# A change to a kernel

A Trainium2 kernel in Tile for eight cores. Each change is traced through the code before it is run; then its result is given, and at the end why.

## The inputs

From the reference program:

~~~python
kernel_name = 'mk_adj_resnorm_d1_adj_512_66fe6e'
~~~

The reference program's inputs, by name, type and shape, before any split over the cores:

~~~text
x: bfloat16 [128, 128, 512]
adj: bfloat16 [128, 128, 128]
L0_gnn_W1: bfloat16 [1024, 512]
L0_gnn_b1: bfloat16 [1024]
L0_gnn_gamma: bfloat16 [1024]
L0_gnn_beta: bfloat16 [1024]
L0_gnn_W2: bfloat16 [512, 1024]
L0_gnn_b2: bfloat16 [512]
~~~

## The kernel

This version passes the check below.

~~~python
import numpy as np
from concourse import bass, mybir
from concourse.libnrt import PhysicalAddress, get_dma_mask_from_physical, logical_to_physical_core_id
N_CORES = 8
G = 16
C = 128
D = 512
HID = 1024
HT = HID // 128
DK = D // 128
GROUPS = [2] * 7 + [1, 1]
SENDS = [(2 * k, 2, 0, 512) for k in range(5)] + [(g, 1, 0, 512) for g in range(10, 15)] + [
    (15, 1, 0, 256), (15, 1, 256, 256)]
N_DRAM = 4
EPS = 1e-5
FLT_MIN = 1.1754943508222875e-38
def input_shard_spec():
    m = ("core_a", "core_b", "hbm")
    return {
        "x": (m, None, None),
        "adj": (m, None, None),
        "L0_gnn_W2": (m, None),
    }
def kernel(tc, ins, outs):
    nc = tc.nc
    bf = mybir.dt.bfloat16
    f32 = mybir.dt.float32
    AF = mybir.ActivationFunctionType
    OP = mybir.AluOpType
    AX = mybir.AxisListType
    ET = mybir.EngineType
    x, adj = ins["x"], ins["adj"]
    w1, w2 = ins["L0_gnn_W1"], ins["L0_gnn_W2"]
    b1, b2 = ins["L0_gnn_b1"], ins["L0_gnn_b2"]
    gamma, beta = ins["L0_gnn_gamma"], ins["L0_gnn_beta"]
    out = outs[0]
    recv_dram = [nc.dram_tensor(f"recv_d{k}", (7, SENDS[k][1], C, D), bf) for k in range(N_DRAM)]
    from contextlib import ExitStack
    with ExitStack() as es:
        P = lambda name, bufs=1: es.enter_context(tc.sbuf_pool(name=name, bufs=bufs))
        const = P("const")
        recvp = P("recvp")
        ap_ = P("ap", 2)
        axp = P("axp", 2)
        rtp = P("rtp", 2)
        r2p = P("r2p", 2)
        xpp = P("xpp", 2)
        tp = P("tp", 3)
        zp = P("zp", 3)
        resp = P("resp", 3)
        smp = P("smp", 3)
        PS = lambda name, bufs: es.enter_context(tc.psum_pool(name=name, bufs=bufs))
        ps_u = PS("ps_u", 2)
        ps_z = PS("ps_z", 2)
        ps_y = PS("ps_y", 1)
        ps_p = PS("ps_p", 2)
        ps_s = PS("ps_s", 1)
        recv = [None] * N_DRAM + [
            recvp.tile([128, 7, SENDS[k][1], SENDS[k][3]], bf, name=f"recv{k}") for k in range(N_DRAM, len(SENDS))
        ]
        xt = const.tile([128, G, D], bf, name="xt")
        adjt = const.tile([128, 4, 512], bf, name="adjt")
        wb = const.tile([128, 4, 128], bf, name="wb")
        w1n = const.tile([128, 8, 512], bf, name="w1n")
        w1T = const.tile([128, 8, 4, 128], bf, name="w1T")
        w2n = const.tile([64, HID], bf, name="w2n")
        vecs = const.tile([24, 128], bf, name="vecs")
        vcol = const.tile([128, 24], f32, name="vcol")
        vcolb = const.tile([128, 24], bf, name="vcolb")
        b2n = const.tile([128, D], bf, name="b2n")
        b2h = const.tile([128, D], bf, name="b2h")
        gall = const.tile([128, 8, 576], bf, name="gall")
        ident = const.tile([128, 128], bf, name="ident")
        ident2 = const.tile([128, 128], bf, name="ident2")
        ones = const.tile([128, 128], bf, name="ones")
        ind = const.tile([128, 4], bf, name="ind")
        epst = const.tile([128, 1], f32, name="epst")
        AT = const.tile([128, G, 128], bf, name="AT")
        def load_adj(q):
            nc.sync.dma_start(out=adjt[:, q, :], in_=adj[4 * q:4 * q + 4].rearrange("g (p i) e -> (g p) (i e)", i=4))
        def load_wb(q0, q1):
            src = adj[:, 0, :].rearrange("(q g) e -> g q e", g=4)[:, q0:q1, :].unsqueeze(1).to_broadcast(
                [4, 32, q1 - q0, 128])
            nc.sync.dma_start(out=wb[:, q0:q1, :], in_=src)
        def load_w1(c):
            nc.sync.dma_start(out=w1n[:, 2 * c:2 * c + 2, :],
                              in_=w1[256 * c:256 * c + 256, :].rearrange("(t p) d -> p t d", p=128))
        def load_x(eng, g0, n):
            eng.dma_start(out=xt[:, g0:g0 + n, :], in_=x[g0:g0 + n].rearrange("g c d -> c g d"))
        es2 = ExitStack()
        es2.enter_context(tc.manual_schedule())
        load_adj(0)
        load_wb(0, 1)
        load_w1(0)
        load_x(nc.sync, 0, 2)
        load_w1(1)
        nc.sync.dma_start(out=w2n[:], in_=w2[:, :])
        load_w1(2)
        load_w1(3)
        load_x(nc.sync, 2, 2)
        load_adj(1)
        load_wb(1, 2)
        nc.sync.dma_start(out=b2n[:], in_=b2[:].unsqueeze(0).to_broadcast([128, D]))
        for q in (2, 3):
            load_adj(q)
            load_wb(q, q + 1)
        nc.vector.memset(ones[:], 1.0)
        nc.gpsimd.affine_select(
            out=ident[:], in_=ones[:], compare_op=OP.is_equal, fill=0.0, base=0,
            pattern=[[-1, 128]], channel_multiplier=1)
        nc.vector.memset(epst[:], EPS)
        for i, v in enumerate((b1, gamma, beta)):
            nc.gpsimd.dma_start(out=vecs[8 * i:8 * i + 8, :], in_=v[:].rearrange("(t p) -> t p", p=128))
        nc.gpsimd.affine_select(
            out=ident2[:], in_=ones[:], compare_op=OP.is_equal, fill=0.0, base=0,
            pattern=[[-1, 128]], channel_multiplier=1)
        nc.gpsimd.tensor_scalar(out=ident2[:], in0=ident2[:], scalar1=2.0, scalar2=None, op0=OP.mult)
        nc.vector.memset(ind[:], 0.0)
        for g in range(4):
            nc.vector.memset(ind[32 * g:32 * g + 32, g:g + 1], 1.0)
        warm = smp.tile([128, 1], f32, name="warm")
        nc.scalar.activation(warm[:], epst[:], AF.Sqrt)
        groups = [list(range(8))]
        shared = [gall[:]] + [r[:] for r in recv if r is not None] + [r[:] for r in recv_dram]
        n_steps = len(GROUPS)
        starts = [sum(GROUPS[:k]) for k in range(n_steps)]
        with tc.collective(replica_groups=groups, shared_outs=shared, sems=1 + len(SENDS)) as cc:
            def a_pre(q):
                H = ap_.tile([128, 4, 128], bf, name="H")
                a = adjt[:, q, :].rearrange("k (i e) -> k i e", i=4)
                nc.vector.tensor_scalar(out=H[:], in0=a, scalar1=0.0, scalar2=None, op0=OP.not_equal)
                prod = ap_.tile([128, 4, 128], bf, name="prod")
                dsum = smp.tile([128, 4], f32, name="dsum")
                for i in range(4):
                    nc.vector.scalar_tensor_tensor(out=prod[:, i, :], in0=a[:, i, :], scalar=0.0, in1=wb[:, q, :],
                                                   op0=OP.not_equal, op1=OP.mult, accum_out=dsum[:, i:i + 1])
                dn = smp.tile([128, 4], f32, name="dn")
                nc.vector.tensor_scalar(out=dn[:], in0=dsum[:], scalar1=FLT_MIN, scalar2=None, op0=OP.max)
                nc.vector.reciprocal(dn[:], dn[:])
                nc.vector.scalar_tensor_tensor(out=dn[:], in0=dsum[:], scalar=0.0, in1=dn[:],
                                               op0=OP.is_gt, op1=OP.mult)
                Hd = ap_.tile([128, 4, 128], bf, name="Hd")
                for i in range(4):
                    nc.vector.tensor_scalar(out=Hd[:, i, :], in0=H[:, i, :], scalar1=dn[:, i:i + 1], scalar2=None,
                                            op0=OP.mult)
                return H, Hd
            def a_t1(H):
                pdeg = ps_s.tile([128, 4], f32, name="sp")
                for i in range(4):
                    nc.tensor.matmul(pdeg[:], lhsT=H[:, i, :], rhs=ind[:], start=(i == 0), stop=(i == 3))
                bi = smp.tile([128, 4], f32, name="bi")
                nc.vector.tensor_scalar(out=bi[:], in0=pdeg[:], scalar1=1.0, scalar2=None, op0=OP.max)
                nc.vector.reciprocal(bi[:], bi[:])
                pT = ps_p.tile([128, 2, 4, 128], bf, name="pp")
                for i in range(4):
                    nc.tensor.transpose(pT[:, 0, i, :], H[:, i, :], ident[:])
                htb = ap_.tile([128, 512], bf, name="htb")
                nc.scalar.copy(htb[:].rearrange("e (k i) -> e i k", i=4), pT[:, 0])
                return pT, htb, bi
            def a_t2(Hd, pT, bi, halves=1):
                for i in range(4):
                    nc.tensor.transpose(pT[:, 1, i, :], Hd[:, i, :], ident[:])
                hts = ap_.tile([128, 512], bf, name="hts")
                w = 4 // halves
                for h in range(halves):
                    gsl = slice(h * w, h * w + w)
                    nc.vector.tensor_tensor(
                        out=hts[:].rearrange("e (g p i) -> e i g p", g=4, i=4)[:, :, gsl],
                        in0=pT[:, 1].rearrange("e i (g p) -> e i g p", g=4)[:, :, gsl],
                        in1=bi[:, gsl].unsqueeze(1).unsqueeze(3).to_broadcast([128, 4, w, 32]), op=OP.mult)
                return hts
            def a_s(q, htb, hts, g0=0, g1=4):
                pS = ps_p.tile([128, g1 - g0, 128], f32, name="pp")
                for g in range(g0, g1):
                    cs = slice(128 * g, 128 * g + 128)
                    nc.tensor.matmul(pS[:, g - g0, :], lhsT=htb[:, cs], rhs=hts[:, cs], start=True, stop=True)
                nc.scalar.copy(AT[:, 4 * q + g0:4 * q + g1, :], pS[:])
            def w1_chunk(c, pool, name, engs):
                pw = pool.tile([128, 2, 4, 128], bf, name=name)
                for t in range(2):
                    for dk in range(DK):
                        nc.tensor.transpose(pw[:, t, dk, :], w1n[:, 2 * c + t, dk * 128:(dk + 1) * 128], ident[:])
                if engs == "a":
                    nc.scalar.copy(w1T[:, 2 * c:2 * c + 2], pw[:])
                else:
                    nc.vector.tensor_copy(w1T[:, 2 * c:2 * c + 2], pw[:])
            def build_ax(g0, n, engs):
                ax = axp.tile([128, DK, n, 128], bf, name="ax")
                for j in range(n):
                    px = ps_p.tile([128, DK, 128], f32, name="pp")
                    for dk in range(DK):
                        nc.tensor.matmul(px[:, dk, :], lhsT=xt[:, g0 + j, dk * 128:(dk + 1) * 128],
                                         rhs=AT[:, g0 + j, :], start=True, stop=True)
                    if engs[j] == "a":
                        nc.scalar.copy(ax[:, :, j, :], px[:])
                    else:
                        nc.vector.tensor_copy(ax[:, :, j, :], px[:])
                return ax
            H, Hd = a_pre(0)
            pT, htb, bi = a_t1(H)
            w1_chunk(0, ps_u, "pu", "a")
            hts = a_t2(Hd, pT, bi, 2)
            pv = ps_s.tile([128, 24], f32, name="sp")
            nc.tensor.matmul(pv[:], lhsT=vecs[:], rhs=ident[:24, :24], start=True, stop=True)
            nc.vector.tensor_copy(vcol[:], pv[:])
            nc.vector.tensor_copy(vcolb[:], pv[:])
            pg = ps_y.tile([128, 8, 64], bf, name="py")
            for t in range(HT):
                nc.tensor.transpose(pg[:, t, :], w2n[:, t * 128:(t + 1) * 128], ident[:64, :64])
            w2T = const.tile([128, 8, 64], bf, name="w2T")
            nc.vector.tensor_copy(w2T[:], pg[:])
            a_s(0, htb, hts, 0, 2)
            wg = const.tile([128, 8, 64], f32, name="wg")
            nc.gpsimd.tensor_tensor(out=wg[:], in0=w2T[:],
                                    in1=vcol[:, 8:16].unsqueeze(2).to_broadcast([128, 8, 64]), op=OP.mult)
            ax = build_ax(0, GROUPS[0], "va")
            w1_chunk(1, ps_u, "pu", "v")
            def w2_mid():
                pb = ps_s.tile([128, 2, 64], f32, name="sp")
                for m in range(2):
                    for t in range(HT):
                        nc.tensor.matmul(pb[:, m, :],
                                         lhsT=vcolb[:, 8 * (m + 1) + t:8 * (m + 1) + t + 1].to_broadcast([128, 128]),
                                         rhs=w2T[:, t, :], start=(t == 0), stop=(t == HT - 1))
                gs = const.tile([128, 576], bf, name="gs")
                mean = const.tile([128, 64], f32, name="mean")
                nc.vector.tensor_scalar(out=mean[:], in0=pb[:, 0, :], scalar1=1.0 / HID, scalar2=None, op0=OP.mult)
                nc.vector.tensor_tensor(out=gs[:, 0:512].rearrange("p (t o) -> p t o", t=8), in0=wg[:],
                                        in1=mean[:].unsqueeze(1).to_broadcast([128, 8, 64]), op=OP.subtract)
                nc.vector.tensor_copy(gs[:, 512:576], pb[:, 1, :])
                inc = cc.remote_dma_broadcast_einops(
                    gall[:], gs[:], remote_sem=cc.sems[0], repeat="R p f -> S p R f")
                for g in range(4, G, 4):
                    load_x(nc.gpsimd, g, 4)
                nc.gpsimd.tensor_scalar(out=b2h[:], in0=b2n[:], scalar1=0.5, scalar2=None, op0=OP.mult)
                return inc
            def layer1(k, n, ax, hooks, rT, r2):
                for t in range(HT):
                    pu = ps_u.tile([128, n * 128], f32, name="pu")
                    for dk in range(DK):
                        nc.tensor.matmul(pu[:], lhsT=w1T[:, t, dk, :],
                                         rhs=ax[:, dk].rearrange("p a b -> p (a b)"),
                                         start=(dk == 0), stop=(dk == DK - 1))
                    nc.scalar.activation(rT[:, t, :], pu[:], AF.Relu, bias=vcol[:, t:t + 1], scale=1.0)
                    if t in hooks:
                        hooks[t]()
                return rT, r2
            def trees_pool(n, rT):
                sl = r2p.tile([128, 2, 2, n * 128], bf, name="sl")
                if n > 1:
                    s1 = r2p.tile([128, 4, n * 128], bf, name="s1")
                    nc.gpsimd.tensor_tensor(out=s1[:], in0=rT[:, 0:4, :], in1=rT[:, 4:8, :], op=OP.add)
                    nc.gpsimd.tensor_tensor(out=sl[:, 0], in0=s1[:, 0:2, :], in1=s1[:, 2:4, :], op=OP.add)
                return sl
            def squares(rT, r2, hs=(0, 1)):
                for h in hs:
                    nc.scalar.activation(r2[:, 4 * h:4 * h + 4, :], rT[:, 4 * h:4 * h + 4, :], AF.Square)
            def trees(n, r2, sl):
                l1 = r2p.tile([128, 4, n * 128], bf, name="l1")
                nc.vector.tensor_tensor(out=l1[:], in0=r2[:, 0:4, :], in1=r2[:, 4:8, :], op=OP.add)
                nc.vector.tensor_tensor(out=sl[:, 1], in0=l1[:, 0:2, :], in1=l1[:, 2:4, :], op=OP.add)
            class Stats:
                def __init__(self, k, rT, sl, r2=None):
                    n = GROUPS[k]
                    st = ps_s.tile([128, 2, n], f32, name="sp")
                    for j in range(n):
                        cs = slice(j * 128, (j + 1) * 128)
                        for m, (full, part) in enumerate(((rT if n == 1 else None, 0), (r2, 1))):
                            src, cnt = (full, HT) if full is not None else (sl[:, part], 2)
                            for t in range(cnt):
                                nc.tensor.matmul(st[:, m, j:j + 1], lhsT=src[:, t, cs], rhs=ones[:, 0:1],
                                                 start=(t == 0), stop=(t == cnt - 1))
                    ss = smp.tile([128, 2, n], f32, name="ss")
                    nc.vector.tensor_scalar(out=ss[:], in0=st[:], scalar1=1.0 / HID, scalar2=None, op0=OP.mult)
                    self.var = var = smp.tile([128, n], f32, name="var")
                    nc.vector.tensor_tensor(out=var[:], in0=ss[:, 0, :], in1=ss[:, 0, :], op=OP.mult)
                    nc.vector.tensor_tensor(out=var[:], in0=ss[:, 1, :], in1=var[:], op=OP.subtract)
                    nc.vector.tensor_scalar(out=var[:], in0=var[:], scalar1=0.0, scalar2=EPS, op0=OP.max, op1=OP.add)
                    self.rstd = smp.tile([128, n], f32, name="rstd")
                def root(self):
                    nc.scalar.activation(self.var[:], self.var[:], AF.Sqrt)
                def recip(self):
                    nc.vector.reciprocal(self.rstd[:], self.var[:])
            def stats(k, rT, sl):
                st = Stats(k, rT, sl)
                st.root()
                st.recip()
                return st.rstd
            def z_mm(pz, rT, j, hooks):
                cs = slice(j * 128, (j + 1) * 128)
                for t in range(HT):
                    nc.tensor.matmul(pz[:], lhsT=rT[:, t, cs], rhs=gall[:, :, t * 64:(t + 1) * 64],
                                     start=(t == 0), stop=(t == HT - 1))
                    if (j, t) in hooks:
                        hooks[(j, t)]()
            def z_out(p, pz, rstd, j):
                zs = zp.tile([128, 8, 64], bf, name="zs")
                nc.vector.scalar_tensor_tensor(
                    out=zs[:], in0=pz[:].rearrange("p (a b) -> p a b", b=64), scalar=rstd[:, j:j + 1],
                    in1=gall[:, :, 512:576], op0=OP.mult, op1=OP.add)
                p.zss.append(zs)
            def layer2a(k, rT, rstd, p, hooks):
                for j in range(GROUPS[k]):
                    pz = ps_z.tile([128, D], f32, name="pz")
                    z_mm(pz, rT, j, hooks)
                    z_out(p, pz, rstd, j)
            class LastGraph:
                h = 256
                def __init__(self, k):
                    g, h = starts[k], self.h
                    self.g = g
                    self.pys = [ps_y.tile([128, h], f32, name="py"), ps_s.tile([128, h], f32, name="sp")]
                    for i in range(2):
                        cs = slice(i * h, i * h + h)
                        nc.tensor.matmul(self.pys[i][:], lhsT=AT[:, g, :], rhs=gall[:, 4 * i:4 * i + 4, 512:576],
                                         start=True, stop=False)
                        nc.tensor.matmul(self.pys[i][:], lhsT=ident2[:], rhs=xt[:, g, cs], start=False, stop=False)
                        nc.tensor.matmul(self.pys[i][:], lhsT=ones[0:1, :], rhs=b2n[0:1, cs], start=False, stop=False)
                def out(self, pz, rstd):
                    h, pys = self.h, self.pys
                    zs = zp.tile([128, D], bf, name="zs")
                    nc.vector.tensor_scalar(out=zs[:, 0:h], in0=pz[:, 0:h], scalar1=rstd[:], scalar2=None, op0=OP.mult)
                    nc.scalar.activation(zs[:, h:D], pz[:, h:D], AF.Copy, scale=rstd[:])
                    bs = smp.tile([128, 2, 6], f32, name="bs2")
                    for i in range(2):
                        nc.tensor.matmul(pys[i][:], lhsT=AT[:, self.g, :], rhs=zs[:, i * h:i * h + h],
                                         start=False, stop=True)
                        nc.vector.bn_stats(out=bs[:, i, :], in_=pys[i][:])
                    mv = smp.tile([128, 2], f32, name="mvl")
                    nc.vector.bn_aggr(out=mv[:], in_=bs[:])
                    sd = smp.tile([128, 1], f32, name="sd")
                    nc.scalar.activation(sd[:], mv[:, 1:2], AF.Sqrt, bias=epst[:])
                    nc.vector.reciprocal(sd[:], sd[:])
                    nm = smp.tile([128, 1], f32, name="nm")
                    nc.vector.scalar_tensor_tensor(out=nm[:], in0=mv[:, 0:1], scalar=-1.0, in1=sd[:],
                                                   op0=OP.mult, op1=OP.mult)
                    res = [resp.tile([128, 1, h], bf, name=f"resh{i}", bufs=1) for i in range(2)]
                    nc.vector.tensor_scalar(out=res[0][:, 0, :], in0=pys[0][:], scalar1=sd[:], scalar2=nm[:],
                                            op0=OP.mult, op1=OP.add)
                    nc.scalar.activation(res[1][:, 0, :], pys[1][:], AF.Identity, bias=nm[:], scale=sd[:])
                    send(len(SENDS) - 2, res[0][:])
                    send(len(SENDS) - 1, res[1][:])
            class L2b:
                def __init__(self, k):
                    self.k, self.g0, self.n = k, starts[k], GROUPS[k]
                    self.single = (self.g0 >= 10)
                    self.zss, self.xps, self.ts = [], [], []
                    self.mv = smp.tile([128, self.n, 2], f32, name="mv")
                def y(self, j):
                    py = ps_y.tile([128, D], f32, name="py")
                    nc.tensor.matmul(py[:], lhsT=AT[:, self.g0 + j, :], rhs=self.zss[j][:].rearrange("p a b -> p (a b)"),
                                     start=True, stop=True)
                    tt = tp.tile([128, D], f32, name="tt")
                    nc.vector.scalar_tensor_tensor(out=tt[:], in0=self.xps[j][:], scalar=2.0, in1=py[:],
                                                   op0=OP.mult, op1=OP.add)
                    bs = smp.tile([128, 6], f32, name="bs")
                    nc.vector.bn_stats(out=bs[:], in_=tt[:])
                    nc.vector.bn_aggr(out=self.mv[:, j, :], in_=bs[:])
                    self.ts.append(tt)
                def xp(self):
                    for j in range(self.n):
                        xp = xpp.tile([128, D], f32, name=f"xp{j}")
                        nc.gpsimd.tensor_tensor(out=xp[:], in0=xt[:, self.g0 + j, :], in1=b2h[:], op=OP.add)
                        self.xps.append(xp)
                def root(self, j):
                    self.sd = smp.tile([128, 1], f32, name="sd")
                    nc.scalar.activation(self.sd[:], self.mv[:, j, 1:2], AF.Sqrt, bias=epst[:])
                def res(self, j):
                    nc.vector.reciprocal(self.sd[:], self.sd[:])
                    res = resp.tile([128, 1, D], bf, name="res1", bufs=2)
                    nc.vector.tensor_scalar(out=res[:, 0, :], in0=self.ts[j][:], scalar1=self.mv[:, j, 0:1],
                                            scalar2=self.sd[:], op0=OP.subtract, op1=OP.mult)
                    send(self.g0 + j - 5, res[:])
                def fin(self, j=None):
                    j0, n, idx = (j, 1, self.g0 + j - 5) if self.single else (0, self.n, self.k)
                    sd = smp.tile([128, n], f32, name="sd")
                    nc.scalar.activation(sd[:], self.mv[:, j0:j0 + n, 1], AF.Sqrt, bias=epst[:])
                    nc.vector.reciprocal(sd[:], sd[:])
                    nm = smp.tile([128, n], f32, name="nm")
                    nc.vector.scalar_tensor_tensor(out=nm[:], in0=self.mv[:, j0:j0 + n, 0], scalar=-1.0, in1=sd[:],
                                                   op0=OP.mult, op1=OP.mult)
                    res = resp.tile([128, n, D], bf, name="res")
                    for j in range(n):
                        nc.scalar.activation(res[:, j, :], self.ts[j0 + j][:], AF.Identity, bias=nm[:, j:j + 1],
                                             scale=sd[:, j:j + 1])
                    send(idx, res[:])
            def send(k, res):
                g0, n, c0, w = SENDS[k]
                sem = cc.sems[1 + k]
                by_rank = out[:, :, c0:c0 + w].rearrange("(r g) c d -> r g c d", g=G)[:, g0:g0 + n]
                for arm in tc.SwitchCoreId([ET.Pool, ET.SP], n=512):
                    rank = arm.logical % 8
                    base = arm.logical - rank
                    node = arm.node_id_4
                    p0 = logical_to_physical_core_id(base, node)
                    if rank != 0:
                        tgt = PhysicalAddress.from_phys(p0, node_id=node)
                        dst = recv[k][:, rank - 1] if recv[k] is not None else \
                            recv_dram[k][rank - 1].rearrange("n c d -> c n d")
                        cc.remote_dma(dst, res, remote_sem=sem, pid=tgt.pnc, routing_id=tgt.rid,
                                      dma_engine_mask=get_dma_mask_from_physical(arm.pa.phys, p0))
                    else:
                        total = sum(
                            bin(get_dma_mask_from_physical(logical_to_physical_core_id(base + r, node), p0)).count("1")
                            for r in range(1, 8))
                        nc.sync.dma_start(out=by_rank[0].rearrange("n c d -> c n d"), in_=res)
                        src = recv[k][:] if recv[k] is not None else recv_dram[k][:]
                        cc.wait_inc(sem, total, acquire=[src])
                        if recv[k] is not None and n == 1:
                            nc.sync.dma_start(out=by_rank[1:8, 0].rearrange("r c d -> c r d"), in_=recv[k][:, :, 0, :])
                        else:
                            for r in range(1, 8):
                                if recv[k] is not None:
                                    nc.sync.dma_start(out=by_rank[r].rearrange("n c d -> c n d"), in_=recv[k][:, r - 1])
                                else:
                                    nc.sync.dma_start(out=by_rank[r], in_=recv_dram[k][r - 1])
            state = {}
            inc = w2_mid()
            es2.close()
            tc.no_sync_barrier()
            prev, pend = None, None
            last = n_steps - 1
            def add(hk, key, fn):
                old = hk.get(key)
                hk[key] = (lambda: (old(), fn())) if old else fn
            def pre(q):
                state["H"] = a_pre(q)
            def tr(q):
                H, Hd = state["H"]
                pT, htb, bi = a_t1(H)
                state["hh"] = (htb, a_t2(Hd, pT, bi))
            for k in range(7):
                n = GROUPS[k]
                hk = {}
                nxt = L2b(k - 1) if k > 0 else None
                if k == 0:
                    add(hk, 0, lambda: w1_chunk(2, ps_z, "pz", "a"))
                    add(hk, 2, lambda: w1_chunk(3, ps_z, "pz", "v"))
                    add(hk, 4, lambda: a_s(0, htb, hts, 2, 4))
                else:
                    add(hk, 1, nxt.xp)
                if pend is not None:
                    add(hk, 0, lambda p=pend: p.y(0))
                    add(hk, 2, lambda p=pend: p.y(1))
                    add(hk, 7, lambda p=pend: p.fin())
                if k in (0, 2, 4):
                    add(hk, 5, lambda q=k // 2 + 1: pre(q))
                if k == 1:
                    add(hk, 1, lambda: tr(1))
                    add(hk, 6, lambda: a_s(1, *state["hh"]))
                if k in (3, 5):
                    add(hk, 3, lambda q=(k + 1) // 2: a_s(q, *state["hh"]))
                rT = rtp.tile([128, HT, n * 128], bf, name="rT")
                r2 = r2p.tile([128, HT, n * 128], bf, name="r2")
                layer1(k, n, ax, hk, rT, r2)
                if k == 0:
                    cc.wait_inc(cc.sems[0], inc, acquire=[gall[:]])
                if prev is not None:
                    rstd = stats(k - 1, *prev)
                ax = build_ax(starts[k + 1], GROUPS[k + 1], "vv")
                squares(rT, r2)
                sl = trees_pool(n, rT)
                hz = {}
                if k in (2, 4):
                    add(hz, (0, 3), lambda q=k // 2 + 1: tr(q))
                if prev is None:
                    trees(n, r2, sl)
                else:
                    add(hz, (1, 2), lambda: trees(n, r2, sl))
                    layer2a(k - 1, prev[0], rstd, nxt, hz)
                    pend = nxt
                prev = (rT, sl)
            tc.no_sync_barrier()
            with tc.manual_schedule():
                p5, p6, p7 = pend, L2b(6), L2b(7)
                p6.xp()
                p7.xp()
                rT6, sl6 = prev
                rT7 = rtp.tile([128, HT, 128], bf, name="rT")
                r27 = r2p.tile([128, HT, 128], bf, name="r2")
                hk = {}
                add(hk, 0, lambda: p5.y(0))
                add(hk, 3, lambda: p5.y(1))
                add(hk, 6, lambda: p5.root(0))
                layer1(7, 1, ax, hk, rT7, r27)
                p5.res(0)
                p5.root(1)
                st6 = Stats(6, rT6, sl6)
                st6.root()
                ax8 = build_ax(15, 1, "v")
                p5.res(1)
                st6.recip()
                squares(rT7, r27)
                pz = ps_z.tile([128, D], f32, name="pz")
                z_mm(pz, rT6, 0, {})
                z_out(p6, pz, st6.rstd, 0)
                sl7 = trees_pool(1, rT7)
                trees(1, r27, sl7)
                pz = ps_z.tile([128, D], f32, name="pz")
                hz = {}
                add(hz, (1, 3), lambda: (p6.y(0), p6.root(0)))
                add(hz, (1, 5), lambda: state.update(st7=Stats(7, rT7, sl7)))
                z_mm(pz, rT6, 1, hz)
                st7 = state["st7"]
                st7.root()
                z_out(p6, pz, st6.rstd, 1)
                p6.res(0)
                st7.recip()
                pz = ps_z.tile([128, D], f32, name="pz")
                z_mm(pz, rT7, 0, {(0, 3): lambda: (p6.y(1), p6.root(1))})
                p6.res(1)
                z_out(p7, pz, st7.rstd, 0)
                rT8 = rtp.tile([128, HT, 128], bf, name="rT")
                r28 = r2p.tile([128, HT, 128], bf, name="r2")
                hk = {}
                add(hk, 4, lambda: p7.y(0))
                add(hk, 5, lambda: squares(rT8, r28, (0,)))
                layer1(8, 1, ax8, hk, rT8, r28)
                squares(rT8, r28, (1,))
                p7.root(0)
                p7.res(0)
                pz = ps_z.tile([128, D], f32, name="pz")
                hz = {}
                def mid():
                    st8 = Stats(8, rT8, None, r28)
                    st8.root()
                    st8.recip()
                    state["st8"] = st8
                    state["lg"] = LastGraph(8)
                add(hz, (0, 5), mid)
                z_mm(pz, rT8, 0, hz)
                state["lg"].out(pz, state["st8"].rstd)
~~~

## The check

Each version is built for the chip and then run in the instruction-level simulator with its race detector on. The run must end, and the outputs must be finite and agree with the reference within bounds. A version can fail by a data race, a semaphore race, a deadlock, NaN or inf, wrong values, a read of memory that it has not written, or a refusal by the build. The simulator fills memory that was never written with NaN and refuses most reads of bytes that still belong to an earlier tile. Tile gives a tile its slot at its first write; tiles of one tag take their slots in the order in which the code first writes them, while other ready work may be reordered; a deadlock over slots is found when the kernel is built.

## Change 1, to the kernel above

~~~diff
--- before.py
+++ after.py
@@ -306,21 +306,30 @@
                     z_out(p, pz, rstd, j)
             class LastGraph:
                 h = 256
-                def __init__(self, k):
-                    g, h = starts[k], self.h
-                    self.g = g
-                    self.pys = [ps_y.tile([128, h], f32, name="py"), ps_s.tile([128, h], f32, name="sp")]
+                def __init__(self, k, rT):
+                    self.g, self.rT = starts[k], rT
+                    self.pzs = [ps_z.tile([128, self.h], f32, name="pz") for _ in range(2)]
+                def z(self, i, hooks):
+                    for t in range(HT):
+                        nc.tensor.matmul(self.pzs[i][:], lhsT=self.rT[:, t, :],
+                                         rhs=gall[:, 4 * i:4 * i + 4, t * 64:(t + 1) * 64],
+                                         start=(t == 0), stop=(t == HT - 1))
+                        if t in hooks:
+                            hooks[t]()
+                def pre(self):
+                    g, h = self.g, self.h
+                    self.pys = [ps_y.tile([128, h], f32, name="py"), ps_p.tile([128, h], f32, name="pp")]
                     for i in range(2):
                         cs = slice(i * h, i * h + h)
                         nc.tensor.matmul(self.pys[i][:], lhsT=AT[:, g, :], rhs=gall[:, 4 * i:4 * i + 4, 512:576],
                                          start=True, stop=False)
                         nc.tensor.matmul(self.pys[i][:], lhsT=ident2[:], rhs=xt[:, g, cs], start=False, stop=False)
                         nc.tensor.matmul(self.pys[i][:], lhsT=ones[0:1, :], rhs=b2n[0:1, cs], start=False, stop=False)
-                def out(self, pz, rstd):
-                    h, pys = self.h, self.pys
+                def out(self, rstd):
+                    h, pys, pzs = self.h, self.pys, self.pzs
                     zs = zp.tile([128, D], bf, name="zs")
-                    nc.vector.tensor_scalar(out=zs[:, 0:h], in0=pz[:, 0:h], scalar1=rstd[:], scalar2=None, op0=OP.mult)
-                    nc.scalar.activation(zs[:, h:D], pz[:, h:D], AF.Copy, scale=rstd[:])
+                    nc.vector.tensor_scalar(out=zs[:, 0:h], in0=pzs[0][:], scalar1=rstd[:], scalar2=None, op0=OP.mult)
+                    nc.scalar.activation(zs[:, h:D], pzs[1][:], AF.Copy, scale=rstd[:])
                     bs = smp.tile([128, 2, 6], f32, name="bs2")
                     for i in range(2):
                         nc.tensor.matmul(pys[i][:], lhsT=AT[:, self.g, :], rhs=zs[:, i * h:i * h + h],
@@ -335,9 +344,9 @@
                     nc.vector.scalar_tensor_tensor(out=nm[:], in0=mv[:, 0:1], scalar=-1.0, in1=sd[:],
                                                    op0=OP.mult, op1=OP.mult)
                     res = [resp.tile([128, 1, h], bf, name=f"resh{i}", bufs=1) for i in range(2)]
-                    nc.vector.tensor_scalar(out=res[0][:, 0, :], in0=pys[0][:], scalar1=sd[:], scalar2=nm[:],
-                                            op0=OP.mult, op1=OP.add)
                     nc.scalar.activation(res[1][:, 0, :], pys[1][:], AF.Identity, bias=nm[:], scale=sd[:])
+                    nc.vector.tensor_scalar(out=res[0][:, 0, :], in0=pys[0][:], scalar1=mv[:, 0:1], scalar2=sd[:],
+                                            op0=OP.subtract, op1=OP.mult)
                     send(len(SENDS) - 2, res[0][:])
                     send(len(SENDS) - 1, res[1][:])
             class L2b:
@@ -362,14 +371,36 @@
                         xp = xpp.tile([128, D], f32, name=f"xp{j}")
                         nc.gpsimd.tensor_tensor(out=xp[:], in0=xt[:, self.g0 + j, :], in1=b2h[:], op=OP.add)
                         self.xps.append(xp)
+                def xpa(self, j):
+                    g = self.g0 + j
+                    pa = ps_s.tile([128, 1], f32, name="sp")
+                    nc.tensor.matmul(pa[:], lhsT=AT[:, g, :], rhs=ones[:, 0:1], start=True, stop=True)
+                    ah = smp.tile([128, 1], f32, name="ah")
+                    nc.vector.tensor_scalar(out=ah[:], in0=pa[:], scalar1=0.5, scalar2=None, op0=OP.mult)
+                    ab = xpp.tile([128, 8, 64], f32, name="ab", bufs=1)
+                    nc.gpsimd.tensor_scalar(out=ab[:], in0=gall[:, :, 512:576], scalar1=ah[:], scalar2=None, op0=OP.mult)
+                    xp = xpp.tile([128, D], f32, name=f"xpa{g}", bufs=1)
+                    nc.gpsimd.tensor_tensor(out=xp[:], in0=xt[:, g, :], in1=b2h[:], op=OP.add)
+                    nc.gpsimd.tensor_tensor(out=xp[:], in0=xp[:], in1=ab[:].rearrange("p a b -> p (a b)"), op=OP.add)
+                    self.xps.append(xp)
+                def z_act(self, pz, rstd, j):
+                    zs = zp.tile([128, 8, 64], bf, name="zs")
+                    nc.scalar.activation(zs[:].rearrange("p a b -> p (a b)"), pz[:], AF.Copy, scale=rstd[:, j:j + 1])
+                    self.zss.append(zs)
                 def root(self, j):
                     self.sd = smp.tile([128, 1], f32, name="sd")
                     nc.scalar.activation(self.sd[:], self.mv[:, j, 1:2], AF.Sqrt, bias=epst[:])
-                def res(self, j):
+                def res(self, j, eng):
                     nc.vector.reciprocal(self.sd[:], self.sd[:])
                     res = resp.tile([128, 1, D], bf, name="res1", bufs=2)
-                    nc.vector.tensor_scalar(out=res[:, 0, :], in0=self.ts[j][:], scalar1=self.mv[:, j, 0:1],
-                                            scalar2=self.sd[:], op0=OP.subtract, op1=OP.mult)
+                    if eng == "v":
+                        nc.vector.tensor_scalar(out=res[:, 0, :], in0=self.ts[j][:], scalar1=self.mv[:, j, 0:1],
+                                                scalar2=self.sd[:], op0=OP.subtract, op1=OP.mult)
+                    else:
+                        nm = smp.tile([128, 1], f32, name="nm")
+                        nc.vector.scalar_tensor_tensor(out=nm[:], in0=self.mv[:, j, 0:1], scalar=-1.0, in1=self.sd[:],
+                                                       op0=OP.mult, op1=OP.mult)
+                        nc.scalar.activation(res[:, 0, :], self.ts[j][:], AF.Identity, bias=nm[:], scale=self.sd[:])
                     send(self.g0 + j - 5, res[:])
                 def fin(self, j=None):
                     j0, n, idx = (j, 1, self.g0 + j - 5) if self.single else (0, self.n, self.k)
@@ -461,6 +492,12 @@
                 squares(rT, r2)
                 sl = trees_pool(n, rT)
                 hz = {}
+                if k == 4:
+                    p6, p7 = L2b(6), L2b(7)
+                    p6.xpa(0)
+                if k == 5:
+                    p6.xpa(1)
+                    p7.xpa(0)
                 if k in (2, 4):
                     add(hz, (0, 3), lambda q=k // 2 + 1: tr(q))
                 if prev is None:
@@ -472,9 +509,7 @@
                 prev = (rT, sl)
             tc.no_sync_barrier()
             with tc.manual_schedule():
-                p5, p6, p7 = pend, L2b(6), L2b(7)
-                p6.xp()
-                p7.xp()
+                p5 = pend
                 rT6, sl6 = prev
                 rT7 = rtp.tile([128, HT, 128], bf, name="rT")
                 r27 = r2p.tile([128, HT, 128], bf, name="r2")
@@ -483,50 +518,49 @@
                 add(hk, 3, lambda: p5.y(1))
                 add(hk, 6, lambda: p5.root(0))
                 layer1(7, 1, ax, hk, rT7, r27)
-                p5.res(0)
+                p5.res(0, "a")
                 p5.root(1)
                 st6 = Stats(6, rT6, sl6)
                 st6.root()
+                p5.res(1, "a")
                 ax8 = build_ax(15, 1, "v")
-                p5.res(1)
                 st6.recip()
+                pz = ps_z.tile([128, D], f32, name="pz")
+                z_mm(pz, rT6, 0, {})
+                p6.z_act(pz, st6.rstd, 0)
                 squares(rT7, r27)
                 pz = ps_z.tile([128, D], f32, name="pz")
-                z_mm(pz, rT6, 0, {})
-                z_out(p6, pz, st6.rstd, 0)
+                z_mm(pz, rT6, 1, {(1, 4): lambda: p6.y(0)})
                 sl7 = trees_pool(1, rT7)
                 trees(1, r27, sl7)
+                p6.z_act(pz, st6.rstd, 1)
+                p6.root(0)
+                p6.res(0, "a")
                 pz = ps_z.tile([128, D], f32, name="pz")
                 hz = {}
-                add(hz, (1, 3), lambda: (p6.y(0), p6.root(0)))
-                add(hz, (1, 5), lambda: state.update(st7=Stats(7, rT7, sl7)))
-                z_mm(pz, rT6, 1, hz)
+                add(hz, (0, 1), lambda: state.update(st7=Stats(7, rT7, sl7)))
+                add(hz, (0, 4), lambda: p6.y(1))
+                z_mm(pz, rT7, 0, hz)
                 st7 = state["st7"]
                 st7.root()
-                z_out(p6, pz, st6.rstd, 1)
-                p6.res(0)
                 st7.recip()
-                pz = ps_z.tile([128, D], f32, name="pz")
-                z_mm(pz, rT7, 0, {(0, 3): lambda: (p6.y(1), p6.root(1))})
-                p6.res(1)
-                z_out(p7, pz, st7.rstd, 0)
+                p7.z_act(pz, st7.rstd, 0)
                 rT8 = rtp.tile([128, HT, 128], bf, name="rT")
                 r28 = r2p.tile([128, HT, 128], bf, name="r2")
                 hk = {}
+                add(hk, 2, lambda: (p6.root(1), p6.res(1, "v")))
                 add(hk, 4, lambda: p7.y(0))
-                add(hk, 5, lambda: squares(rT8, r28, (0,)))
                 layer1(8, 1, ax8, hk, rT8, r28)
-                squares(rT8, r28, (1,))
+                squares(rT8, r28, (0,))
+                nc.vector.tensor_tensor(out=r28[:, 4:8, :], in0=rT8[:, 4:8, :], in1=rT8[:, 4:8, :], op=OP.mult)
                 p7.root(0)
-                p7.res(0)
-                pz = ps_z.tile([128, D], f32, name="pz")
-                hz = {}
+                p7.res(0, "a")
+                lg = LastGraph(8, rT8)
                 def mid():
-                    st8 = Stats(8, rT8, None, r28)
-                    st8.root()
-                    st8.recip()
-                    state["st8"] = st8
-                    state["lg"] = LastGraph(8)
-                add(hz, (0, 5), mid)
-                z_mm(pz, rT8, 0, hz)
-                state["lg"].out(pz, state["st8"].rstd)
+                    state["st8"] = Stats(8, rT8, None, r28)
+                    state["st8"].root()
+                    state["st8"].recip()
+                lg.z(0, {5: mid})
+                lg.z(1, {})
+                lg.pre()
+                lg.out(state["st8"].rstd)
~~~

### Trace

1. Hunks in diff order.
 - `LastGraph.__init__/z/pre`: takes `rT`, makes two [128,256] f32 tiles of tag "pz" (`ps_z`, 2 bufs); the second `pys` half moves from "sp" to "pp" (`ps_p`).
 - `LastGraph.out`: reads `pzs[0]` and `pzs[1]`; the two final normalisations swap order, the vector one using `mv` and `sd`.
 - `L2b.xpa(j)`: new. Reads `AT[:, g, :]`, `ones`, `gall[:, :, 512:576]`, `xt`, `b2h`; uses PSUM tag "sp", `smp` "ah", `xpp` "ab" and f"xpa{g}".
 - `L2b.z_act`: new; ScalarE copy of `pz` with a scale into "zs".
 - `L2b.res(j, eng)`: adds a ScalarE arm with "nm".
 - Main loop: `p6.xpa(0)` at k == 4, `p6.xpa(1)` and `p7.xpa(0)` at k == 5.
 - Tail: `xp()` calls removed, order of stats, z, y and res changed, `LastGraph` called in three parts.

2. PSUM banks. The pools are 2+2+1+2+1 = 8 banks and no pool is added. The "pz" tiles of `LastGraph` first get slots at the writes in `z(0)` and `z(1)`. The earlier users of the two slots are the `rT6` graph 1 and `rT7` tiles; both have been read by `z_act` in earlier code. Each tile has its own bank, so the `start=True` of one group does not clear another's written-bits, which the Trainium skill's PSUM page says it does over the whole 2 KiB bank. `z(0)` with `mid` inside opens `Stats` in "sp", another bank. This closes.

3. SBUF space. Growth: "ab" 2048 B, "xpa12", "xpa13", "xpa14" 2048 B each, "ah" about 96 B. Sum per partition: const about 61,200; recv 14,336 + 5·7,168 + 2·3,584 = 57,344; ap 10,240; axp 4,096; rtp 8,192; r2p 20,480; xpp 8,192 + 8,192; tp 6,144; zp 3,072; resp 9,216; smp about 1,600. Total is near 198,000 B, against about 208 KiB = 212,992 B usable by the skill's SBUF page. It fits.

4. The algebra of `xpa`. Previously z was `pz*rstd + gall[..512:576]` and y = Aᵀ-side matmul of z. Now z omits the second term, so y lacks rowsum(A)·B. `pa` is `AT[:, g, :]` against `ones[:, 0:1]`, that is, that rowsum. `ah` is half of it, `ab` = B·ah, `xp` = x + b2/2 + ab, and `y` forms 2·xp + py. That gives 2x + b2 + rowsum·B + py, the same value. Engine legality: `pa` is in PSUM and read by VectorE; GpSimd reads only `ah`, `gall`, `xt`, `b2h`, `ab`, all SBUF. This closes as long as the operands hold what they should.

5. Who writes `AT[:, g, :]` before `xpa` reads it? `starts` = 0,2,4,6,8,10,12,14,15, so `p6.g0` = 12 and `p7.g0` = 14. The only writer is `nc.scalar.copy(AT[:, 4 * q + g0:4 * q + g1, :], pS[:])` in `a_s(q, ...)`.
 - q = 0: `a_s(0, htb, hts, 0, 2)` in the prologue and `a_s(0, htb, hts, 2, 4)` at k = 0 write rows 0..3.
 - q = 1: `add(hk, 6, lambda: a_s(1, ...))` at k = 1 writes rows 4..7.
 - q = (k+1)//2 for `k in (3, 5)`: at k = 3, q = 2, rows 8..11; at k = 5, q = 3, rows 12..15.
 Rows 12..15 therefore have one writer, hook 3 of `layer1` at k = 5.

6. Where does `p6.xpa(0)` stand? Under `if k == 4:` after `trees_pool` and before `layer2a`. It reads `AT[:, 12, :]`. At that point of the trace the code has written rows 0..11 only. The inputs to q = 3 are not even formed: `pre(3)` ran at hook 5 of k = 4, and `tr(3)` is hung on `hz` key (0, 3) of the following `layer2a`. Could the scheduler move the k = 5 write ahead of the read? Dependencies follow the traced order, so the later write is write-after-read against this matmul and must wait for it. Every schedule reads row 12 before its write.

7. Does any other allocation have those bytes initialised? `AT` is a `bufs=1` tile of `const` with its own name, and no `memset` covers it. `AT` already has its slot from its earlier writes, so the tile as a whole exists and the build has no missing slot to object to. Row 12 of it holds the simulator's NaN fill. The matmul `nc.tensor.matmul(pa[:], lhsT=AT[:, g, :], ...)` therefore consumes bytes never written; `ah`, `ab` and `xpa12` then carry NaN to `p6.y(0)` and graph 12's output. The first event is the read.

8. The k = 5 calls: `p6.xpa(1)` reads row 13 and `p7.xpa(0)` row 14. They follow `layer1(5, ...)`, whose hook 3 ran `a_s(3)`, so these are ordered and correct. The same holds for `build_ax(starts[6], ...)` = rows 12, 13 at k = 5, which explains why row 12 was never needed earlier.

9. "sp" slot. `pa` is read at once by VectorE for `ah`, so "sp" is freed before the next `pdeg` or `Stats` tile. "ab" with one buffer is read by the last GpSimd add of its own `xpa` before the next `xpa` writes it. No cycle.

10. Tail order. `p6.z_act(..., 0)` appends to `zss` before hook (1, 4) calls `y(0)`? `z_mm(pz, rT6, 1, {(1, 4): ...})` comes after it, and its key has j = 1, so it fires. `p6.y(1)` at (0, 4) of the `rT7` pass follows `z_act(..., 1)`. `p6.res(0, "a")` uses `self.sd` before `root(1)` replaces it. `p7.z_act` precedes hook 4 of `layer1(8)`. The send indices are 12+j−5 = 7, 8 and 9, as before. These close.

11. `rT8` takes the `rtp` slot of `rT6`, whose last reads are the two `z_mm` passes and `Stats(6)`, all earlier in code. `r28[:, 4:8, :]` is written by VectorE and rows 0..3 by ScalarE, and both precede `Stats(8)`. The final send order 10, 11 is unchanged. No fault.

12. Weighing. One fault stands: `p6.xpa(0)` at k == 4 reads `AT[:, 12, :]`, one iteration before its only writer. It occurs on every schedule and on all eight cores; nothing before it in the changed code fails. NaN in graph 12's output is its consequence. The forecast is a failure by a read of never-written memory, with NaN as the other face of the same fault.

Verdict before the run: it reads memory that it has not written, or goes out of bounds (chance of passing: 3 in 100).

### Result

The version read memory that it had not written, or went out of bounds.

~~~text
concourse.bass_interp.WorkerFailure: Worker process crashed during simulation: 1 (exit code 1), 2 (exit code 1), 3 (exit code 1), 4 (exit code 1), 5 (exit code 1), 6 (exit code 1), 7 (exit code 1), 8 (exit code 1)
Worker 1 raised RuntimeError: Attempt to read data for sbuf tensor AT_167 (id: 31) accessed memory that's uninitialized
(The other workers' errors are in this exception's `raised`, and on stderr.)
~~~

## Why change 1 failed

Another version passed the same check. Against the failing version:

~~~diff
--- before.py
+++ after.py
@@ -492,10 +492,10 @@
                 squares(rT, r2)
                 sl = trees_pool(n, rT)
                 hz = {}
-                if k == 4:
+                if k == 5:
                     p6, p7 = L2b(6), L2b(7)
                     p6.xpa(0)
-                if k == 5:
+                if k == 6:
                     p6.xpa(1)
                     p7.xpa(0)
                 if k in (2, 4):
~~~

The failing version calls `p6.xpa(0)` under `if k == 4:`. `L2b(6)` has `g0 = starts[6] = 12`, so the first matmul of `xpa`, with `lhsT=AT[:, g, :]`, reads row 12 of `AT`.

The only writer of rows 12 to 15 is `a_s` with q = 3, through `nc.scalar.copy(AT[:, 4 * q + g0:4 * q + g1, :], pS[:])`. That call is hook 3 of `layer1` at k = 5, from `if k in (3, 5)`. At the k = 4 call, rows 0 to 11 alone have been written. The later write comes after this read in the traced code, so no reordering can rescue it. The message names `AT_167` as uninitialized; it does not name the instruction, but by the code this matmul's read of row 12 is the only read of `AT` that comes before the write of its row.

The rule comes from the check: a version can fail by a read of memory that it has not written, and this matmul's read of row 12 is such a read. The repair's `if k == 5:` puts `p6.xpa(0)` after `layer1(5, ...)`, whose hook writes row 12. This is a cure. Moving the other two calls to `if k == 6:` is not needed for this fault, since rows 13 and 14 were already written at k = 5.

A chip would be harmed (not run): by the code, the row sum for graph 12 would come from leftover SBUF bytes and enter its output through `ah`, `ab` and `xp`.

The trace in hindsight. The forecast was right. Steps 5 and 6 decided it: rows 12 to 15 have one writer, at k = 5, and the read stands at k = 4.

Step 4 is false in "GpSimd reads only": the last add also reads `xp`, through `in0=xp[:]`. That tile is in SBUF too, so legality is unchanged.

Step 11 is false in "whose last reads are the two `z_mm` passes and `Stats(6)`": `GROUPS[6]` is 2, so `rT if n == 1 else None` gives None, and `Stats(6, rT6, sl6)` reads `sl6`, not `rT6`.

The message confirms step 7 in "The first event is the read". The read is refused, so the NaN that steps 7 and 12 carry to graph 12's output did not arise in this run. The space sum of step 3 recounts to about 198,000 B.

To carry over. When a change moves a consumer of a tile that is filled slice by slice to an earlier loop trip, compute the exact slice it reads and find the trip and hook whose write covers that slice.
